# Rebalancing of Pool and vector-engine work between the propagation hops and the rank-gather stage: residual add, accumulator clear, node indices and their semaphores

A Trainium2 kernel in raw Bass, reviewed for correctness before it was run.

## The reference

~~~python
import numpy as np
import jax
import jax.numpy as jnp
def _softmax(x, axis=-1):
    return jax.nn.softmax(x, axis=axis)
def _gelu(x):
    return jax.nn.gelu(x, approximate=True)
def _silu(x):
    return jax.nn.silu(x)
def _sigmoid(x):
    return jax.nn.sigmoid(x)
def _layernorm(x, axis=-1, eps=1e-05):
    m = jnp.mean(x, axis=axis, keepdims=True)
    v = jnp.var(x, axis=axis, keepdims=True)
    return (x - m) / jnp.sqrt(v + eps)
def _scatter_add(tgt, idx, src, axis=0):
    return tgt.at[idx].add(src)
def _segment_sum(src, seg, n):
    return jax.ops.segment_sum(src, seg, n)
kernel_name = 'mk_gnn_preln_d2_gnn_r8_07b3c5'
def setup_inputs(seed: int=0):
    np.random.seed(seed)
    _w = jnp.asarray
    def _rec_inputs():
        import jax
        import jax.numpy as jnp
        _gk = jax.random.key(seed)
        x = -0.000202 + 1 * jax.random.normal(jax.random.fold_in(_gk, 1), (12500, 64), jnp.float32)
        src = jax.random.randint(jax.random.fold_in(_gk, 2), (400000,), 0, 12500, jnp.int32)
        dst = jax.random.randint(jax.random.fold_in(_gk, 3), (400000,), 0, 12500, jnp.int32)
        _o = jnp.argsort(dst, stable=True)
        src = src[_o]
        dst = dst[_o]
        edge_attr_32 = jax.random.uniform(jax.random.fold_in(_gk, 12), (400000, 32), jnp.float32, 0.0, 1)
        edge_weight = jax.random.uniform(jax.random.fold_in(_gk, 14), (400000,), jnp.float32, 0.0, 1)
        return (x, src, dst, edge_attr_32, edge_weight)
    x, src, dst, edge_attr_32, edge_weight = _rec_inputs()
    def _L0_gnn_setup():
        import jax, jax.numpy as jnp
        import numpy as np
        N_NODES = 12500
        N_EDGES = 400000
        D_FEAT = 64
        K_HOPS = 3
        key = jax.random.key(seed)
        k1, k2, k3, k4 = jax.random.split(key, 4)
        x = jax.random.normal(k1, (N_NODES, D_FEAT), dtype=jnp.float32)
        edge_weight = jax.random.uniform(k2, (N_EDGES,), dtype=jnp.float32)
        src = jax.random.randint(k3, (N_EDGES,), 0, N_NODES, dtype=jnp.int32)
        dst = jax.random.randint(k4, (N_EDGES,), 0, N_NODES, dtype=jnp.int32)
        return {'x': x, 'edge_weight': edge_weight, 'src': src, 'dst': dst}
    _L0_gnn_all = _L0_gnn_setup()
    _L0_gnn_in = {k: v for k, v in _L0_gnn_all.items() if k in ()}
    del _L0_gnn_all
    def _L1_gnn_setup():
        import jax, jax.numpy as jnp
        import numpy as np
        N_NODES = 6250
        N_EDGES = 100000
        C = 64
        EDGE_DIM = 32
        Z_DIM = 2 * C + EDGE_DIM
        key = jax.random.key(seed)
        ks = jax.random.split(key, 10)
        s = 1.0 / np.sqrt(Z_DIM)
        sm = 1.0 / np.sqrt(C)
        return {'x': jax.random.normal(ks[0], (N_NODES, C), dtype=jnp.float32), 'edge_attr': jax.random.uniform(ks[1], (N_EDGES, EDGE_DIM), dtype=jnp.float32), 'Wf': jax.random.uniform(ks[2], (Z_DIM, C), minval=-s, maxval=s, dtype=jnp.float32), 'bf': jax.random.uniform(ks[3], (C,), minval=-s, maxval=s, dtype=jnp.float32), 'Ws': jax.random.uniform(ks[4], (Z_DIM, C), minval=-s, maxval=s, dtype=jnp.float32), 'bs': jax.random.uniform(ks[5], (C,), minval=-s, maxval=s, dtype=jnp.float32), 'Wm': jax.random.uniform(ks[6], (C, C), minval=-sm, maxval=sm, dtype=jnp.float32), 'bm': jax.random.uniform(ks[7], (C,), minval=-sm, maxval=sm, dtype=jnp.float32), 'edge_index': jax.random.randint(ks[8], (2, N_EDGES), 0, N_NODES, dtype=jnp.int64) if jax.config.jax_enable_x64 else jax.random.randint(ks[8], (2, N_EDGES), 0, N_NODES, dtype=jnp.int32)}
    _L1_gnn_all = _L1_gnn_setup()
    _L1_gnn_in = {k: v for k, v in _L1_gnn_all.items() if k in ('Wf', 'bf', 'Ws', 'bs', 'Wm', 'bm')}
    del _L1_gnn_all
    return {'x': x, 'src': src, 'dst': dst, 'edge_attr_32': edge_attr_32, 'edge_weight': edge_weight, 'L1_gnn_Wf': _L1_gnn_in['Wf'], 'L1_gnn_bf': _L1_gnn_in['bf'], 'L1_gnn_Ws': _L1_gnn_in['Ws'], 'L1_gnn_bs': _L1_gnn_in['bs'], 'L1_gnn_Wm': _L1_gnn_in['Wm'], 'L1_gnn_bm': _L1_gnn_in['bm']}
def reference(x, src, dst, edge_attr_32, edge_weight, L1_gnn_Wf, L1_gnn_bf, L1_gnn_Ws, L1_gnn_bs, L1_gnn_Wm, L1_gnn_bm):
    import jax
    import jax.numpy as jnp
    def _L0_gnn_ref(x, edge_weight, src, dst):
        import jax, jax.numpy as jnp
        import numpy as np
        N_NODES = 12500
        N_EDGES = 400000
        D_FEAT = 64
        K_HOPS = 3
        h = x
        for _ in range(K_HOPS):
            msg = h[src] * edge_weight[:, None]
            h = jax.ops.segment_sum(msg, dst, num_segments=N_NODES)
        return h
    def _L1_gnn_ref(x, edge_attr, Wf, bf, Ws, bs, Wm, bm, edge_index):
        import jax, jax.numpy as jnp
        import numpy as np
        N_NODES = 6250
        N_EDGES = 100000
        C = 64
        EDGE_DIM = 32
        Z_DIM = 2 * C + EDGE_DIM
        src = edge_index[0]
        dst = edge_index[1]
        z = jnp.concatenate([x[dst], x[src], edge_attr], axis=-1)
        msg = jax.nn.sigmoid(z @ Wf + bf) * jax.nn.softplus(z @ Ws + bs)
        agg = jax.ops.segment_sum(msg, dst, num_segments=x.shape[0])
        h = agg + x
        return jax.nn.relu(h @ Wm + bm)
    edge_index = jnp.stack([src, dst])
    h = jnp.maximum(_layernorm(x, axis=-1), 0.0)
    x = x + _L0_gnn_ref(h, edge_weight, src, dst)
    h = jnp.maximum(_layernorm(x, axis=-1), 0.0)
    x = x + _L1_gnn_ref(h, edge_attr_32, L1_gnn_Wf, L1_gnn_bf, L1_gnn_Ws, L1_gnn_bs, L1_gnn_Wm, L1_gnn_bm, edge_index)
    return x
_drawn_inputs = setup_inputs
def setup_inputs(seed=0):
    import zlib
    import numpy as np
    out = dict(_drawn_inputs(seed))
    spreads = {}
    factors = {'x': 2.999,
     'edge_attr_32': 8.0,
     'L1_gnn_Wf': 8.0,
     'L1_gnn_bf': 54.468,
     'L1_gnn_Ws': 8.0,
     'L1_gnn_bs': 46.254,
     'L1_gnn_Wm': 8.0,
     'L1_gnn_bm': 64.0}
    for name, (base, spread) in spreads.items():
        noise = np.random.default_rng([zlib.crc32(name.encode()), seed]).standard_normal(out[name].shape)
        drawn = base * np.exp(spread * noise) if base else spread * noise
        out[name] = jnp.asarray(drawn.astype(out[name].dtype))
    for name, factor in factors.items():
        out[name] = (out[name] * factor).astype(out[name].dtype)
    return out
~~~

## The kernel before

This version passed the check below.

Parts that the change does not touch are left out, as marked.

~~~python
from contextlib import ExitStack
import concourse.bass as bass
from concourse import mybir
P = 128
F32 = mybir.dt.float32
BF16 = mybir.dt.bfloat16
I32 = mybir.dt.int32
ALU = mybir.AluOpType
ACT = mybir.ActivationFunctionType
AX = mybir.AxisListType
DVE_ENGINE = mybir.EngineType.DVE
SP_ENGINE = mybir.EngineType.SP
POOL_ENGINE = mybir.EngineType.Pool
ACT_ENGINE = mybir.EngineType.Activation
HOPS = 3
GROUP = 5
GROUPS_IN_BODY = 5
SLOTS = 3
CONV_BODY = 10
BATCH = 7
BY_ACT = 3
EPS = 1e-5
def build(nc, x, src_t, dst_t, dst_rows, w_t, attr_t, w_f, w_s, b_f, b_s, w_m, b_m, out):
    NODES, FEAT = x.shape
    TILES = src_t.shape[1]
    EDIM = attr_t.shape[0]
    BODY = GROUP * GROUPS_IN_BODY
    ROUNDS = TILES // BODY
    GROUPS = TILES // GROUP
    NT = -(-NODES // P)
    NT_FULL = NODES // P
    NREST = NODES - NT_FULL * P
    NBATCH = NT // BATCH
    RT = -(-(NODES + P) // (P * BATCH)) * BATCH
    RBATCH = RT // BATCH
    RANKS = RT * P
    F2 = 2 * FEAT
    HALVES = [(0, NT // 2), (NT // 2, NT)]
    chunks = [(a, min(a + 512, TILES)) for a in range(0, TILES, 512)]
    assert dst_t.shape[0] == P and TILES % BODY == 0 and NT % BATCH == 0 and FEAT == 64
    CREDIT = BODY
    CONV_ROUNDS = (GROUPS - 1) // CONV_BODY
    TAIL = range(1, GROUPS - CONV_ROUNDS * CONV_BODY)
    assert CONV_BODY % GROUPS_IN_BODY == 0 and CONV_BODY % 2 == 0
    ctx = ExitStack()
    with ctx:
        def sb(name, shape, dt=F32):
            return ctx.enter_context(nc.sbuf_tensor(name, shape, dt))
        def sem(name):
            return ctx.enter_context(nc.semaphore(name))
        def dram(name, shape, dt=F32):
            return nc.dram_tensor(name, shape, dt, kind="Internal").ap()
# ... lines 53 to 85 left out
        BP = BATCH * P
# ... lines 87 to 100 left out
        Q_WIN = 2 * GROUP * 3 * F2 // 2
# ... lines 102 to 111 left out
        psum = ctx.enter_context(nc.psum_tensor("psum", [P, 8 * 512], F32))
# ... lines 113 to 121 left out
        ROW = 96
# ... lines 123 to 148 left out
        h_ready = sem("h_ready")
        table_ready = sem("table_ready")
        tri_ready = sem("tri_ready")
        flags_ready = sem("flags_ready")
# ... lines 153 to 162 left out
        regs_ready = sem("regs_ready")
        idx_ready = sem("idx_ready")
        gather_done = [sem(f"gather_done_{j}") for j in range(BODY)]
        slot_free = sem("slot_free")
        pick_ready = sem("pick_ready")
        sums_ready = sem("sums_ready")
        sums_added = sem("sums_added")
        staged_by_pool = sem("staged_by_pool")
        staged_by_act = sem("staged_by_act")
        acc_zero = sem("acc_zero")
        turn_done = sem("turn_done")
        turn_copied = sem("turn_copied")
        spread_ready = sem("spread_ready")
        batch_done = sem("batch_done")
        batch_kept = sem("batch_kept")
        residual_done = sem("residual_done")
        node_stored = sem("node_stored")
        node_loaded = sem("node_loaded")
        node_idx_ready = sem("node_idx_ready")
        node_rows = [[sem(f"node_rows_{s}_{m}") for m in range(BATCH)] for s in range(2)]
        node_used = sem("node_used")
        squares_ready = sem("squares_ready")
        centred = sem("centred")
        x_added = sem("x_added")
        q_turned = sem("q_turned")
        q_copied = sem("q_copied")
        q_done = sem("q_done")
        q_kept = sem("q_kept")
        q_stored = sem("q_stored")
        f_staged = sem("f_staged")
        f_turned = sem("f_turned")
        f_copied = sem("f_copied")
        f_done = sem("f_done")
        p_staged = sem("p_staged")
        p_turned = sem("p_turned")
        p_copied = sem("p_copied")
        p_done = sem("p_done")
        p_kept = sem("p_kept")
        p_stored = sem("p_stored")
# ... lines 202 to 222 left out
        def batches(eng, stages, base=0):
            peeled = len(stages) // 2 * 2
            def step(k, o, looped):
                for d, stage_of in enumerate(stages):
                    if looped or 0 <= k - d < NBATCH:
                        stage_of(base + k - d, k - d, (o - d) % 2)
            for k in range(peeled):
                step(k, k, False)
            with eng.Fori(0, (NBATCH - peeled) // 2) as b:
                for s in range(2):
# ... lines 233 to 245 left out
        def _(sp):
            sp.wait_ge(tail_zeroed, 1)
            for n, (a, z1) in enumerate(HALVES):
                z1 = min(z1, NT_FULL)
                sp.dma_start(xs[:, a:z1, :], x[a * P:z1 * P].rearrange("(k p) f -> p k f", p=P)).then_inc(x_half[n], 16)
            sp.dma_start(xs[0:NREST, NT_FULL, :], x[NT_FULL * P:NODES]).then_inc(x_half[1], 16)
            sp.dma_start(src[:, 0:TILES], src_t).then_inc(src_loaded, 16)
            sp.dma_start(src[:, TILES:TILES + BODY], src_t[:, 0:BODY]).then_inc(src_loaded, 16)
# ... lines 254 to 261 left out
            for n, (a, z1) in enumerate(HALVES):
                sp.wait_ge(h_ready, n + 1)
                sp.dma_start(h_table_v[:, a:z1, :], h[:, a:z1, :]).then_inc(table_ready, 8 * NBATCH)
            sp.wait_ge(base_ready, 1)
            sp.dma_start(base_dram.rearrange("t o -> o t"), base_row).then_inc(base_stored, 16)
# ... lines 267 to 272 left out
            with sp.Fori(0, HOPS) as hop:
                with sp.Fori(0, NBATCH) as b:
                    sp.wait_ge(batch_kept, hop * NBATCH + b + (CREDIT + 1))
                    sp.dma_start(h_table_v[:, bass.ds(b * BATCH, BATCH), :],
                                 h[:, bass.ds(b * BATCH, BATCH), :]).then_inc(table_ready, 16)
            sp.wait_ge(batch_kept, CREDIT + HOPS * NBATCH)
            sp.dma_start(node_dram.rearrange("r o -> o r"), acc[FEAT:FEAT + 1, :]).then_inc(node_stored, 16)
            sp.wait_ge(node_stored, 16)
            sp.dma_start(node_f[:, :], node_dram.rearrange("(p j) o -> p (j o)", p=P)).then_inc(node_loaded, 16)
            sp.wait_ge(table_ready, 16 * NBATCH * (HOPS + 1))
            for n, (a, z1) in enumerate(HALVES):
                sp.wait_ge(h_ready, n + 3)
                sp.dma_start(h_table_v[:, a:z1, :], h[:, a:z1, :]).then_inc(table_ready, 8 * NBATCH)
            def store_parts(b):
                sp.wait_ge(q_kept, b + (CREDIT + 1))
                sp.dma_start(rank_v[:, bass.ds(b * BATCH, BATCH), :, :], parts_out).then_inc(q_stored, 16)
            with sp.Fori(0, NBATCH) as b:
                sp.wait_ge(p_kept, b + (CREDIT + 1))
                sp.dma_start(src_table_v[:, bass.ds(b * BATCH, BATCH), :], rows_out[0]).then_inc(p_stored, 16)
                store_parts(b)
            for b in range(NBATCH, RBATCH):
                store_parts(b)
            sp.wait_ge(q_stored, 16 * (CREDIT + RBATCH))
            def load_group(g, s):
# ... lines 297 to 299 left out
                sp.wait_ge(z_done, g + (CREDIT - 1))
                sp.dma_start(attr[:, s, :], attr_t[:, bass.ds(g * (GROUP * P), GROUP * P)]).then_inc(group_loaded[s], 16)
                for j in range(GROUP):
                    sp.dma_start(q_win[:, s, j, :], dst_by_rank[bass.ds(ranks[j], P), :]).then_inc(group_loaded[s], 16)
            with sp.Fori(0, GROUPS // 2) as i:
                for s in range(2):
# ... lines 306 to 322 left out
            sp.wait_ge(out_stored[1], 16 * (CREDIT + NBATCH // 2 + 1))
        @block.gpsimd
        def _(pool):
            nc.gpsimd.iota(iota_i[:, :], pattern=[[1, P]], base=0, channel_multiplier=0).then_inc(consts_made, 1)
            nc.gpsimd.iota(part_i[:, :], pattern=[[0, 1]], base=0, channel_multiplier=1).then_inc(consts_made, 1)
            nc.gpsimd.iota(nbase_i[:, :], pattern=[[P, NT]], base=0, channel_multiplier=0).then_inc(consts_made, 1)
            def gather(out_ap, table, index, done):
                pool.indirect_dma_start(out=out_ap, out_offset=None, in_=table,
                                        in_offset=bass.IndirectOffsetOnAxis(ap=index, axis=0)).then_inc(done, 16)
            def gather_group(phase, i, q, table, width):
                g = (phase * ROUNDS + i) * GROUPS_IN_BODY + q
                pool.wait_ge(idx_ready, g + 1)
                pool.wait_ge(slot_free, g * GROUP + GROUP)
                pool.sem_inc(pool_passed, 1)
                for j in range(GROUP):
                    k = q * GROUP + j
                    gather(gathered[:, k, 0:width], table, idx[:, k:k + 1], gather_done[k])
            def stage_batch(n, k, s):
                stage_windows(POOL_ENGINE, nc.gpsimd.tensor_copy, k, s, range(BY_ACT, BATCH),
                              lambda: pool.wait_ge(turn_done, n + (CREDIT - 1)), staged_by_pool)
            def gather_hop(hop, first_round):
                with pool.Fori(first_round, ROUNDS) as i:
                    for q in range(GROUPS_IN_BODY):
                        gather_group(hop, i, q, h_table, FEAT)
                pool.wait_ge(sums_added, (hop + 1) * TILES + CREDIT)
                pool.wait_ge(first_loaded, 16)
                pool.sem_inc(pool_passed, 1)
                batches(pool, [stage_batch], hop * NBATCH)
            pool.wait_ge(table_ready, 16 * NBATCH)
            for q in range(GROUPS_IN_BODY):
                gather_group(0, 0, q, h_table, FEAT)
            pool.wait_ge(at_ready, 1)
            pool.wait_ge(base_stored, 16)
            gather(dst_at, dst_rows, small_i[0:NT, 0:1], at_gathered)
            gather(small[0:NT, 0:1], base_dram, small_i[0:NT, 0:1], at_gathered)
            gather_hop(0, 1)
            with pool.Fori(1, HOPS) as hop:
                pool.wait_ge(table_ready, (hop + 1) * (16 * NBATCH))
                pool.sem_inc(pool_passed, 1)
                gather_hop(hop, 0)
            pool.wait_ge(table_ready, 16 * NBATCH * (HOPS + 1))
            for a, z1 in HALVES:
                nc.gpsimd.tensor_tensor(xs[:, a:z1, :], xs[:, a:z1, :], h[:, a:z1, :], ALU.add).then_inc(x_added, 1)
            pool.wait_ge(table_ready, 16 * NBATCH * (HOPS + 2))
            def gather_ranks(b, s):
                pool.wait_ge(node_idx_ready, b + 1)
                pool.wait_ge(node_used, b + (CREDIT - 1))
                pool.sem_inc(pool_passed, 1)
                for m in range(BATCH):
                    gather(node_rows_at[:, s, m, :], h_table, node_idx[:, s, m:m + 1], node_rows[s][m])
            with pool.Fori(0, NBATCH // 2) as b:
                for s in range(2):
                    gather_ranks(b * 2 + s, s)
            for b in range(NBATCH, RBATCH):
                gather_ranks(b, b % 2)
            pool.wait_ge(p_stored, 16 * (CREDIT + NBATCH))
            with pool.Fori(0, ROUNDS) as i:
                for q in range(GROUPS_IN_BODY):
                    gather_group(HOPS, i, q, src_table, F2)
            pool.wait_ge(sums_added, (HOPS + 1) * TILES + CREDIT)
            batches(pool, [stage_batch], HOPS * NBATCH)
            def stage_rows(n, k, s):
                pool.wait_ge(f_turned, n + (CREDIT - 1))
                nc.gpsimd.tensor_copy(stage[s][:, :, 0:FEAT], h[:, bass.ds(n * BATCH, BATCH), :]).then_inc(f_staged, 1)
            pool.wait_ge(batch_kept, CREDIT + (HOPS + 1) * NBATCH)
            batches(pool, [stage_rows])
        @block.scalar
        def _(act):
# ... lines 391 to 399 left out
            def std(n):
                a, z1 = HALVES[(n - 1) % 2]
                act.wait_ge(centred, n)
                nc.scalar.activation(squares[n % 2][:, 0:z1 - a, :], h[:, a:z1, :], ACT.Square).then_inc(squares_ready, 1)
# ... lines 404 to 415 left out
            def scale_group(phase, i, q):
# ... lines 417 to 419 left out
                act.wait_ge(sums_ready, g * GROUP + (CREDIT - GROUP))
                nc.scalar.copy(msg[:, q % SLOTS, :, FEAT], first_dst[:, bass.ds(t, GROUP)])
                for j in range(GROUP):
                    k = q * GROUP + j
                    act.wait_ge(gather_done[k], r * 16 + 16)
                    nc.scalar.activation(msg[:, q % SLOTS, j, 0:FEAT], gathered[:, k, 0:FEAT], ACT.Copy,
                                         scale=w[:, bass.ds(t + j, 1)]).then_inc(slot_free, 1)
            def stage_batch(n, k, s):
                stage_windows(ACT_ENGINE, nc.scalar.copy, k, s, range(BY_ACT),
# ... lines 429 to 432 left out
            def keep_batch(n, k, s):
                act.wait_ge(batch_done, n + (CREDIT + 1))
                nc.scalar.copy(h[:, bass.ds(k * BATCH, BATCH), :], ps_b[s][:, :, 0:FEAT]).then_inc(batch_kept, 1)
            act.wait_ge(w_loaded, 16)
            act.wait_ge(flags_ready, 2)
            with act.Fori(0, HOPS) as hop:
                with act.Fori(0, ROUNDS) as i:
                    for q in range(GROUPS_IN_BODY):
                        scale_group(hop, i, q)
                act.wait_ge(sums_added, (hop + 1) * TILES + CREDIT)
                act.wait_ge(first_loaded, 16)
                act.sem_inc(act_passed, 1)
                batches(act, [stage_batch, copy_turned, keep_batch], hop * NBATCH)
            std(3)
            std(4)
            act.wait_ge(h_ready, 4)
            act.wait_ge(residual_done, 1)
            def copy_node_rows(b):
                act.wait_ge(q_turned, b + 1)
                nc.scalar.copy(turned[1][0:FEAT, :, :], ps_a[1][0:FEAT, :, :]).then_inc(q_copied, 1)
            with act.Fori(0, NBATCH) as b:
                act.wait_ge(p_turned, b + CREDIT)
                nc.scalar.copy(p_stage[:, :, 0:FEAT], h[:, bass.ds(b * BATCH, BATCH), :]).then_inc(p_staged, 1)
                act.wait_ge(p_turned, b + (CREDIT + 1))
                nc.scalar.copy(turned[0][0:FEAT, :, :], ps_a[0][0:FEAT, :, :]).then_inc(p_copied, 1)
                copy_node_rows(b)
            for b in range(NBATCH, RBATCH):
                copy_node_rows(b)
            def turn_pick(g):
                act.wait_ge(pick_turned, g + 1)
                nc.scalar.copy(pick_t, ps_turn).then_inc(pick_t_ready, 1)
            def gate_of(g):
                act.wait_ge(gate_arg, g + 1)
                nc.scalar.activation(lg[:, :, 0:FEAT], lg[:, :, 0:FEAT], ACT.Exp).then_inc(gate_ready, 1)
            def log_terms(g, s):
                act.wait_ge(z_ready, g + 1)
                nc.scalar.activation(e, zs[s], ACT.Abs).then_inc(act_steps, 1)
# ... lines 470 to 486 left out
            conv_step(0, 0)
            with act.Fori(0, CONV_ROUNDS) as i:
                for o in range(1, CONV_BODY + 1):
                    conv_step(i, o)
            for o in TAIL:
                conv_step(CONV_ROUNDS, o)
            act.wait_ge(sums_added, (HOPS + 1) * TILES + CREDIT)
            batches(act, [stage_batch, copy_turned], HOPS * NBATCH)
            act.wait_ge(residual_done, 2)
            def copy_rows(n, k, s):
                act.wait_ge(f_turned, n + (CREDIT + 1))
                nc.scalar.copy(turned[s][0:FEAT, :, :], ps_a[s][0:FEAT, :, :]).then_inc(f_copied, 1)
            batches(act, [copy_rows])
        @block.tensor
        def _(pe):
            pe.sem_inc(sums_ready, CREDIT)
            pe.sem_inc(p_turned, CREDIT)
            pe.sem_inc(z_done, CREDIT)
            pe.sem_inc(node_used, CREDIT)
            pe.sem_inc(turn_done, CREDIT)
            pe.sem_inc(batch_done, CREDIT)
            pe.sem_inc(f_turned, CREDIT)
            pe.wait_ge(tri_ready, 1)
            pe.wait_ge(flags_ready, 1)
            for n, (a, z1) in enumerate(chunks):
                pe.matmul(psum[:, n * 512:n * 512 + z1 - a], tri[:, :], is_first[:, a:z1],
                          start=True, stop=True).then_inc(rel_turned, 1)
            for n, (a, z1) in enumerate(chunks):
                pe.wait_ge(rel_copied, n + 1)
                if a == 0:
                    pe.matmul(psum[0:1, 0:1], ident[:, 0:1], is_first[:, 0:1], start=True, stop=True)
                    pe.matmul(psum[0:1, 1:z1], ident[:, 0:1], is_first[:, 1:z1], start=True, stop=False)
                    pe.matmul(psum[0:1, 1:z1], tri[:, P - 1:P], is_first[:, 0:z1 - 1],
                              start=False, stop=True).then_inc(rel_turned, 1)
                else:
                    to = psum[0:1, n * 512:n * 512 + z1 - a]
                    pe.matmul(to, ident[:, 0:1], is_first[:, a:z1], start=True, stop=False)
# ... lines 524 to 540 left out
            def spread_batch(n, k, s):
                pe.wait_ge(spread_ready, n + 1)
                pe.wait_ge(batch_kept, n + (CREDIT - 1))
                for m in range(BATCH):
                    mm = pe.matmul(ps_b[s][:, m, 0:FEAT], spread[s][:, m, :], turned[s][:, m, 0:FEAT], start=True, stop=True)
                mm.then_inc(batch_done, 1)
            with pe.Fori(0, HOPS) as hop:
                with pe.Fori(0, ROUNDS) as i:
                    for q in range(GROUPS_IN_BODY):
# ... lines 550 to 554 left out
                for m in range(BATCH):
                    mm = pe.transpose(ps_a[0][0:FEAT, m, :], p_stage[:, m, 0:FEAT], ident[:, :])
                mm.then_inc(p_turned, 1)
            def turn_ranks(i, s):
                for m in range(BATCH):
                    pe.wait_ge(node_rows[s][m], i * 16 + 16)
                pe.sem_inc(pe_passed, 1)
                for m in range(BATCH):
                    mm = pe.transpose(ps_a[1][0:FEAT, m, :], node_rows_at[:, s, m, :], ident[:, :])
                mm.then_inc(q_turned, 1)
            def project_nodes(b):
                pe.wait_ge(p_copied, b + 1)
                pe.wait_ge(p_kept, b + CREDIT)
                for m in range(BATCH):
                    mm = pe.matmul(ps_b[0][:, m, :], turned[0][0:FEAT, m, :], w_src[:, :], start=True, stop=True)
                mm.then_inc(p_done, 1)
            def project_ranks(b):
                pe.wait_ge(q_copied, b + 1)
                pe.sem_inc(node_used, 1)
                pe.wait_ge(q_kept, b + CREDIT)
                for m in range(BATCH):
                    mm = pe.matmul(ps_b[1][:, m, :], turned[1][0:FEAT + 1, m, :], w_dst[:, :], start=True, stop=True)
                mm.then_inc(q_done, 1)
            pe.wait_ge(weights_loaded, 16 * 10)
            pe.wait_ge(residual_done, 1)
            with pe.Fori(0, NBATCH // 2) as i:
                for s in range(2):
                    turn_nodes(i * 2 + s)
                    turn_ranks(i, s)
                    project_nodes(i * 2 + s)
                    project_ranks(i * 2 + s)
            for b in range(NBATCH, RBATCH):
                turn_ranks(b // 2, b % 2)
                project_ranks(b)
            pe.wait_ge(p_kept, CREDIT + NBATCH)
            pe.wait_ge(q_kept, CREDIT + RBATCH)
            PHASE0 = HOPS * TILES
            def turn_picks(i, o):
                g = i * CONV_BODY + o
# ... lines 594 to 630 left out
            for o in TAIL:
                conv_step(CONV_ROUNDS, o)
            batches(pe, [turn_batch, spread_batch], HOPS * NBATCH)
            def turn_rows(n, k, s):
                pe.wait_ge(f_staged, n + 1)
# ... lines 636 to 647 left out
        def _(dve):
            v = nc.vector
            count = [0]
            def step(ins):
                count[0] += 1
                ins.then_inc(dve_chain, 1)
                dve.wait_ge(dve_chain, count[0])
            v.memset(xs[:, NT_FULL, :], 0.0).then_inc(tail_zeroed, 1)
            dve.sem_inc(sums_added, CREDIT)
            dve.sem_inc(p_kept, CREDIT)
            dve.sem_inc(q_kept, CREDIT)
            dve.sem_inc(batch_kept, CREDIT)
            dve.sem_inc(z_read, CREDIT)
            dve.sem_inc(msg_ready, CREDIT)
            dve.sem_inc(f_kept, CREDIT)
            step(v.memset(dst_before[0:1, 0:1], -1))
            step(v.memset(eps[:, :], EPS))
            dve.wait_ge(consts_made, 3)
            step(v.tensor_copy(iota[:, :], iota_i[:, :]))
            step(v.tensor_copy(part[:, 0:1], part_i[:, :]))
            step(v.tensor_copy(nbase[:, :], nbase_i[:, :]))
            step(v.tensor_scalar(part[:, 1:2], part[:, 0:1], 1.0, None, ALU.is_ge))
            step(v.tensor_scalar(part[:, 2:3], part[:, 0:1], float(P), None, ALU.mult))
            step(v.tensor_scalar(ident[:, :], iota[:, :], part[:, 0:1], None, ALU.is_equal))
            v.tensor_scalar(tri[:, :], iota[:, :], part[:, 0:1], part[:, 1:2], ALU.is_ge, ALU.mult).then_inc(tri_ready, 1)
            def layer_norm(n):
                for half, (a, z1) in enumerate(HALVES):
                    mean, hh = stats[:, 0, a:z1], h[:, a:z1, :]
                    if n == 0:
                        dve.wait_ge(x_half[half], 16 * (half + 1))
                    else:
                        dve.wait_ge(x_added, half + 1)
                    step(v.tensor_reduce(mean, xs[:, a:z1, :], AX.X, ALU.add))
                    step(v.tensor_scalar(mean, mean, 1.0 / FEAT, None, ALU.mult))
                    v.tensor_tensor(hh, xs[:, a:z1, :], mean.unsqueeze(2).to_broadcast([P, z1 - a, FEAT]),
                                    ALU.subtract).then_inc(centred, 1)
                for half, (a, z1) in enumerate(HALVES):
                    hh = h[:, a:z1, :]
                    dve.wait_ge(squares_ready, 2 * n + half + 1)
                    v.tensor_reduce(stats[:, 1, a:z1], squares[(half + 1) % 2][:, 0:z1 - a, :], AX.X, ALU.add).then_inc(var_ready, 1)
                    dve.wait_ge(std_ready, 2 * n + half + 1)
                    step(v.reciprocal(stats[:, 3, a:z1], stats[:, 2, a:z1]))
                    v.scalar_tensor_tensor(out=hh, in0=hh, scalar=0.0,
                                           in1=stats[:, 3, a:z1].unsqueeze(2).to_broadcast([P, z1 - a, FEAT]),
                                           op0=ALU.max, op1=ALU.mult).then_inc(h_ready, 1)
            layer_norm(0)
            dve.wait_ge(src_loaded, 32)
            v.tensor_copy(idx[:, :], src[:, 0:BODY]).then_inc(idx_ready, GROUPS_IN_BODY)
            dve.wait_ge(dst_loaded, 48)
            v.tensor_tensor(is_first, dst_now, dst_before, ALU.not_equal).then_inc(flags_ready, 1)
# ... lines 698 to 701 left out
            dve.wait_ge(rel_turned, 2 * len(chunks))
            step(v.tensor_scalar(is_last_below, last_dst, part[0:NT, 2:3], None, ALU.is_lt))
            step(v.tensor_reduce(small[0:NT, 1:2], is_last_below, AX.X, ALU.add))
            step(v.tensor_scalar(small[0:NT, 1:2], small[0:NT, 1:2], float(TILES - 1), None, ALU.min))
            v.tensor_copy(small_i[0:NT, 0:1], small[0:NT, 1:2]).then_inc(at_ready, 1)
            step(v.memset(ones_row, 1.0))
            dve.wait_ge(steps_ready, len(chunks))
            v.tensor_tensor_scan(base_row, ones_row, steps_row, -1.0, ALU.mult, ALU.add).then_inc(base_ready, 1)
            dve.wait_ge(base_ready, 1)
            v.tensor_copy(base_regs.rearrange("o (g e) -> o g e", e=8)[:, :, 0:GROUP],
                          base_row.rearrange("o (g e) -> o g e", e=GROUP)).then_inc(regs_ready, 1)
            dve.wait_ge(at_gathered, 32)
            step(v.tensor_scalar(below, dst_at, part[0:NT, 2:3], None, ALU.is_lt))
            step(v.tensor_tensor(differs[:, 1:P], dst_at[:, 1:P], dst_at[:, 0:P - 1], ALU.not_equal))
            step(v.memset(differs[:, 0:1], 1.0))
            step(v.tensor_tensor(below, below, differs, ALU.mult))
            step(v.tensor_reduce(small[0:NT, 2:3], below, AX.X, ALU.add))
            step(v.tensor_tensor(small[0:NT, 3:4], small[0:NT, 2:3], small[0:NT, 0:1], ALU.add))
            v.tensor_copy(small_i[0:NT, 1:2], small[0:NT, 3:4]).then_inc(first_ready, 1)
            dve.wait_ge(first_ready, 1)
            def next_indices(t, q):
                v.tensor_copy(idx[:, q * GROUP:(q + 1) * GROUP],
                              src[:, bass.ds(t + BODY, GROUP)]).then_inc(idx_ready, 1)
            def make_pick(g, s, j):
                v.tensor_scalar(pick[:, s, j, :], iota[:, :], rel[:, bass.ds(g * GROUP + j, 1)], None,
                                ALU.is_equal).then_inc(pick_ready, 1)
            def load_bases(g):
                _, ranks = nc.values_load_multi_w_load_instructions(
                    base_regs[:, bass.ds(g * 8, GROUP)], engines=[DVE_ENGINE],
                    min_val=0, max_val=RANKS - P,
                    skip_runtime_bounds_check_because="ranks are below the number of nodes")
                return ranks
            def add_sums(n0, ranks, rows, ps_sum, between):
                dve.wait_ge(sums_ready, n0 + (CREDIT + GROUP))
                for j in range(GROUP):
                    dve.wait_ge(sums_added, n0 + (CREDIT + j))
                    to = acc[0:rows, bass.ds(ranks[j], P)]
                    v.tensor_tensor(to, to, ps_sum[0:rows, j, :], ALU.add).then_inc(sums_added, 1)
                    between(j)
            def make_spread(n, k, s):
                dve.wait_ge(turn_copied, n + 1)
                dve.wait_ge(batch_done, n + (CREDIT - 1))
                for m in range(BATCH):
                    ins = v.tensor_scalar(spread[s][:, m, :], iota[:, :], nbase[:, bass.ds(k * BATCH + m, 1)],
                                          turned[s][:, m, FEAT:FEAT + 1], ALU.add, ALU.is_equal)
                ins.then_inc(spread_ready, 1)
            def hop_step(hop, i, q):
                g = i * GROUPS_IN_BODY + q
                def ahead(j):
                    if not isinstance(i, int) or g + 1 < GROUPS:
                        make_pick(g + 1, (q + 1) % GROUPS_IN_BODY, j)
                add_sums(hop * TILES + g * GROUP, load_bases(g), FEAT + 1, ps_sums[q % SLOTS], ahead)
                next_indices(g * GROUP, q)
            dve.wait_ge(rel_copied, len(chunks))
            with dve.Fori(0, HOPS) as hop:
                v.memset(acc[0:FEAT + 1, :], 0.0).then_inc(acc_zero, 1)
                dve.wait_ge(acc_zero, hop + 1)
                dve.sem_inc(dve_passed, 1)
                for j in range(GROUP):
                    make_pick(0, 0, j)
                with dve.Fori(0, ROUNDS - 1) as i:
                    for q in range(GROUPS_IN_BODY):
                        hop_step(hop, i, q)
                for q in range(GROUPS_IN_BODY):
                    hop_step(hop, ROUNDS - 1, q)
                batches(dve, [make_spread], hop * NBATCH)
                dve.wait_ge(turn_done, (hop + 1) * NBATCH + CREDIT)
            dve.wait_ge(table_ready, 16 * NBATCH * (HOPS + 1))
            layer_norm(1)
            dve.wait_ge(h_ready, 4)
            step(v.memset(turned[0][FEAT:FEAT + 1, :, :], 1.0))
            v.memset(turned[1][FEAT:FEAT + 1, :, :], 1.0).then_inc(residual_done, 1)
            dve.wait_ge(node_loaded, 16)
            step(v.tensor_copy(node_i[:, :], node_f[:, :]))
            def keep_products(b):
                dve.wait_ge(p_done, b + 1)
                dve.wait_ge(p_stored, b * 16 + 16 * CREDIT)
                v.tensor_copy(rows_out[0], ps_b[0]).then_inc(p_kept, 1)
            def keep_parts(b):
                dve.wait_ge(q_done, b + 1)
                dve.wait_ge(q_stored, b * 16 + 16 * CREDIT)
                k = b * 3
                v.tensor_copy(parts_out[:, :, 0, :], ps_b[1]).then_inc(split_steps, 1)
                dve.wait_ge(split_steps, k + 1)
                v.tensor_tensor(rest, ps_b[1], parts_out[:, :, 0, :], ALU.subtract).then_inc(split_steps, 1)
                dve.wait_ge(split_steps, k + 2)
                v.tensor_copy(parts_out[:, :, 1, :], rest).then_inc(split_steps, 1)
                dve.wait_ge(split_steps, k + 3)
                v.tensor_tensor(parts_out[:, :, 2, :], rest, parts_out[:, :, 1, :], ALU.subtract).then_inc(q_kept, 1)
            def next_nodes(b, s):
                dve.wait_ge(node_used, b + (CREDIT - 1))
                v.tensor_copy(node_idx[:, s, :], node_i[:, bass.ds(b * BATCH, BATCH)]).then_inc(node_idx_ready, 1)
            next_nodes(0, 0)
            v.memset(acc[0:FEAT, :], 0.0).then_inc(acc_zero, 1)
            with dve.Fori(0, NBATCH // 2) as i:
                for s in range(2):
                    next_nodes(i * 2 + s + 1, 1 - s)
                    keep_products(i * 2 + s)
                    keep_parts(i * 2 + s)
            for b in range(NBATCH, RBATCH):
                if b > NBATCH:
                    next_nodes(b, b % 2)
                keep_parts(b)
            dve.wait_ge(p_stored, 16 * (CREDIT + NBATCH))
            dve.wait_ge(q_stored, 16 * (CREDIT + RBATCH))
            dve.wait_ge(acc_zero, HOPS + 1)
            def edge_sum(i, o):
                g, q = i * CONV_BODY + o, o % GROUPS_IN_BODY
                dve.wait_ge(z_done, g + (CREDIT + 1))
                for j in range(GROUP):
                    dve.wait_ge(gather_done[q * GROUP + j],
                                i * (16 * CONV_BODY // GROUPS_IN_BODY) + 16 * (o // GROUPS_IN_BODY + HOPS * ROUNDS + 1))
                v.tensor_tensor(zs[o % 2], ps_z, gathered[:, q * GROUP:(q + 1) * GROUP, :], ALU.add).then_inc(z_ready, 1)
                dve.wait_ge(z_ready, g + 1)
                dve.sem_inc(slot_free, GROUP)
                dve.sem_inc(z_read, 1)
            def log_sums(g, z):
                dve.wait_ge(logs_ready, g + 1)
                v.scalar_tensor_tensor(out=lg[:, :, 0:FEAT], in0=z[:, :, 0:FEAT], scalar=0.0, in1=lg[:, :, 0:FEAT],
                                       op0=ALU.min, op1=ALU.subtract).then_inc(gate_arg, 1)
                v.scalar_tensor_tensor(out=lg[:, :, FEAT:F2], in0=z[:, :, FEAT:F2], scalar=0.0, in1=lg[:, :, FEAT:F2],
                                       op0=ALU.max, op1=ALU.add).then_inc(soft_ready, 1)
            def messages(g, s):
                dve.wait_ge(gate_ready, g + 1)
                dve.wait_ge(soft_ready, g + 1)
                v.tensor_tensor(msg[:, s, :, 0:FEAT], lg[:, :, 0:FEAT], lg[:, :, FEAT:F2], ALU.mult).then_inc(msg_ready, 1)
            def conv_step(i, o):
# ... lines 829 to 841 left out
                if looped or g:
                    add_sums(g * GROUP + (HOPS * TILES - GROUP), ranks, FEAT, ps_sums[(o - 1) % 2], ahead)
                else:
                    for j in range(GROUP):
                        ahead(j)
# ... lines 847 to 856 left out
            add_sums((GROUPS - 1) * GROUP + HOPS * TILES, load_bases(GROUPS - 1), FEAT, ps_sums[(GROUPS - 1) % 2], lambda j: None)
            dve.wait_ge(sums_added, (HOPS + 1) * TILES + CREDIT)
            def add_batch(n, k, s):
                dve.wait_ge(batch_done, n + (CREDIT + 1))
                to = h[:, bass.ds(k * BATCH, BATCH), :]
                v.tensor_tensor(to, to, ps_b[s][:, :, 0:FEAT], ALU.add).then_inc(batch_kept, 1)
            batches(dve, [make_spread, add_batch], HOPS * NBATCH)
            dve.wait_ge(batch_kept, CREDIT + (HOPS + 1) * NBATCH)
            step(v.memset(turned[0][FEAT:FEAT + 1, :, :], 1.0))
            v.memset(turned[1][FEAT:FEAT + 1, :, :], 1.0).then_inc(residual_done, 1)
            def result(n, k, s):
                dve.wait_ge(f_done, n + 1)
                dve.wait_ge(out_stored[s], (n - s) * 8 + 16 * CREDIT)
                v.scalar_tensor_tensor(out=rows_out[s][:, :, 0:FEAT], in0=ps_b[s][:, :, 0:FEAT], scalar=0.0,
                                       in1=xs[:, bass.ds(n * BATCH, BATCH), :],
                                       op0=ALU.max, op1=ALU.add).then_inc(f_kept, 1)
            batches(dve, [result])
def kernel(x, src, dst, edge_attr_32, edge_weight, L1_gnn_Wf, L1_gnn_bf, L1_gnn_Ws, L1_gnn_bs, L1_gnn_Wm, L1_gnn_bm):
# ... lines 875 to 894 left out
    args = [nc.dram_tensor(name, a.shape, mybir.dt.from_np(a.dtype), kind="ExternalInput").ap()
            for name, a in arrays.items()]
    out = nc.dram_tensor("out", arrays["x"].shape, F32, kind="ExternalOutput").ap()
# ... lines 898 to 901 left out
~~~

## The change

After the third hop, the residual add `xs += h` is split so that the vector engine adds the first half while Pool adds the second. Both start as soon as the last batch is in `h`, without waiting for its store to DRAM. Pool also takes over clearing `acc[0:FEAT, :]` and copying `node_idx` for its own rank gathers, which frees the vector engine for the projections. The separate `node_used` credit goes away, and `q_turned` now carries the credit that frees a row slot.

~~~diff
--- before.py
+++ after.py
@@ -177,11 +177,11 @@
         batch_kept = sem("batch_kept")
         residual_done = sem("residual_done")
         node_stored = sem("node_stored")
         node_loaded = sem("node_loaded")
+        nodes_ready = sem("nodes_ready")
         node_idx_ready = sem("node_idx_ready")
         node_rows = [[sem(f"node_rows_{s}_{m}") for m in range(BATCH)] for s in range(2)]
-        node_used = sem("node_used")
         squares_ready = sem("squares_ready")
         centred = sem("centred")
         x_added = sem("x_added")
         q_turned = sem("q_turned")
@@ -359,15 +359,18 @@
             with pool.Fori(1, HOPS) as hop:
                 pool.wait_ge(table_ready, (hop + 1) * (16 * NBATCH))
                 pool.sem_inc(pool_passed, 1)
                 gather_hop(hop, 0)
-            pool.wait_ge(table_ready, 16 * NBATCH * (HOPS + 1))
-            for a, z1 in HALVES:
-                nc.gpsimd.tensor_tensor(xs[:, a:z1, :], xs[:, a:z1, :], h[:, a:z1, :], ALU.add).then_inc(x_added, 1)
+            pool.wait_ge(batch_kept, CREDIT + HOPS * NBATCH)
+            a, z1 = HALVES[1]
+            nc.gpsimd.tensor_tensor(xs[:, a:z1, :], xs[:, a:z1, :], h[:, a:z1, :], ALU.add).then_inc(x_added, 1)
+            nc.gpsimd.memset(acc[0:FEAT, :], 0.0).then_inc(acc_zero, 1)
             pool.wait_ge(table_ready, 16 * NBATCH * (HOPS + 2))
+            pool.wait_ge(nodes_ready, 1)
             def gather_ranks(b, s):
+                pool.wait_ge(q_turned, b + (CREDIT - 1))
+                nc.gpsimd.tensor_copy(node_idx[:, s, :], node_i[:, bass.ds(b * BATCH, BATCH)]).then_inc(node_idx_ready, 1)
                 pool.wait_ge(node_idx_ready, b + 1)
-                pool.wait_ge(node_used, b + (CREDIT - 1))
                 pool.sem_inc(pool_passed, 1)
                 for m in range(BATCH):
                     gather(node_rows_at[:, s, m, :], h_table, node_idx[:, s, m:m + 1], node_rows[s][m])
             with pool.Fori(0, NBATCH // 2) as b:
@@ -447,9 +450,9 @@
             std(4)
             act.wait_ge(h_ready, 4)
             act.wait_ge(residual_done, 1)
             def copy_node_rows(b):
-                act.wait_ge(q_turned, b + 1)
+                act.wait_ge(q_turned, b + (CREDIT + 1))
                 nc.scalar.copy(turned[1][0:FEAT, :, :], ps_a[1][0:FEAT, :, :]).then_inc(q_copied, 1)
             with act.Fori(0, NBATCH) as b:
                 act.wait_ge(p_turned, b + CREDIT)
                 nc.scalar.copy(p_stage[:, :, 0:FEAT], h[:, bass.ds(b * BATCH, BATCH), :]).then_inc(p_staged, 1)
@@ -501,9 +504,9 @@
         def _(pe):
             pe.sem_inc(sums_ready, CREDIT)
             pe.sem_inc(p_turned, CREDIT)
             pe.sem_inc(z_done, CREDIT)
-            pe.sem_inc(node_used, CREDIT)
+            pe.sem_inc(q_turned, CREDIT)
             pe.sem_inc(turn_done, CREDIT)
             pe.sem_inc(batch_done, CREDIT)
             pe.sem_inc(f_turned, CREDIT)
             pe.wait_ge(tri_ready, 1)
@@ -569,9 +572,8 @@
                     mm = pe.matmul(ps_b[0][:, m, :], turned[0][0:FEAT, m, :], w_src[:, :], start=True, stop=True)
                 mm.then_inc(p_done, 1)
             def project_ranks(b):
                 pe.wait_ge(q_copied, b + 1)
-                pe.sem_inc(node_used, 1)
                 pe.wait_ge(q_kept, b + CREDIT)
                 for m in range(BATCH):
                     mm = pe.matmul(ps_b[1][:, m, :], turned[1][0:FEAT + 1, m, :], w_dst[:, :], start=True, stop=True)
                 mm.then_inc(q_done, 1)
@@ -674,10 +676,10 @@
                 for half, (a, z1) in enumerate(HALVES):
                     mean, hh = stats[:, 0, a:z1], h[:, a:z1, :]
                     if n == 0:
                         dve.wait_ge(x_half[half], 16 * (half + 1))
-                    else:
-                        dve.wait_ge(x_added, half + 1)
+                    elif half == 1:
+                        dve.wait_ge(x_added, 1)
                     step(v.tensor_reduce(mean, xs[:, a:z1, :], AX.X, ALU.add))
                     step(v.tensor_scalar(mean, mean, 1.0 / FEAT, None, ALU.mult))
                     v.tensor_tensor(hh, xs[:, a:z1, :], mean.unsqueeze(2).to_broadcast([P, z1 - a, FEAT]),
                                     ALU.subtract).then_inc(centred, 1)
@@ -765,15 +767,18 @@
                 for q in range(GROUPS_IN_BODY):
                     hop_step(hop, ROUNDS - 1, q)
                 batches(dve, [make_spread], hop * NBATCH)
                 dve.wait_ge(turn_done, (hop + 1) * NBATCH + CREDIT)
+            dve.wait_ge(batch_kept, CREDIT + HOPS * NBATCH)
+            a, z1 = HALVES[0]
+            step(v.tensor_tensor(xs[:, a:z1, :], xs[:, a:z1, :], h[:, a:z1, :], ALU.add))
             dve.wait_ge(table_ready, 16 * NBATCH * (HOPS + 1))
             layer_norm(1)
             dve.wait_ge(h_ready, 4)
             step(v.memset(turned[0][FEAT:FEAT + 1, :, :], 1.0))
             v.memset(turned[1][FEAT:FEAT + 1, :, :], 1.0).then_inc(residual_done, 1)
             dve.wait_ge(node_loaded, 16)
-            step(v.tensor_copy(node_i[:, :], node_f[:, :]))
+            v.tensor_copy(node_i[:, :], node_f[:, :]).then_inc(nodes_ready, 1)
             def keep_products(b):
                 dve.wait_ge(p_done, b + 1)
                 dve.wait_ge(p_stored, b * 16 + 16 * CREDIT)
                 v.tensor_copy(rows_out[0], ps_b[0]).then_inc(p_kept, 1)
@@ -787,21 +792,13 @@
                 dve.wait_ge(split_steps, k + 2)
                 v.tensor_copy(parts_out[:, :, 1, :], rest).then_inc(split_steps, 1)
                 dve.wait_ge(split_steps, k + 3)
                 v.tensor_tensor(parts_out[:, :, 2, :], rest, parts_out[:, :, 1, :], ALU.subtract).then_inc(q_kept, 1)
-            def next_nodes(b, s):
-                dve.wait_ge(node_used, b + (CREDIT - 1))
-                v.tensor_copy(node_idx[:, s, :], node_i[:, bass.ds(b * BATCH, BATCH)]).then_inc(node_idx_ready, 1)
-            next_nodes(0, 0)
-            v.memset(acc[0:FEAT, :], 0.0).then_inc(acc_zero, 1)
             with dve.Fori(0, NBATCH // 2) as i:
                 for s in range(2):
-                    next_nodes(i * 2 + s + 1, 1 - s)
                     keep_products(i * 2 + s)
                     keep_parts(i * 2 + s)
             for b in range(NBATCH, RBATCH):
-                if b > NBATCH:
-                    next_nodes(b, b % 2)
                 keep_parts(b)
             dve.wait_ge(p_stored, 16 * (CREDIT + NBATCH))
             dve.wait_ge(q_stored, 16 * (CREDIT + RBATCH))
             dve.wait_ge(acc_zero, HOPS + 1)
~~~

## The check

The check is the build for the chip, then a run in the instruction-level simulator with its race detector on. The run must end, and the outputs must be finite and agree with the reference within bounds. The ways it can end:

A. it passes
B. a data race: two accesses to the same memory (SBUF, PSUM or DRAM) that nothing orders, a PSUM bank conflict among them
C. a semaphore race: a wait that different increments can meet, or an increment or clear that is not ordered with a wait and can change what the wait sees
D. deadlock or hang: instructions wait on each other for ever, whether the build finds the cycle, the simulator stops, or the run times out
E. NaN or inf turns up in an output or on the way
F. wrong values: finite, but they differ from the reference by more than the check allows
G. a read of memory that was never written or still holds another tile's data, or an access out of bounds
H. the build refuses the kernel: no space, an operand or instruction that the hardware rules do not allow, or a check of the builder such as low-precision accumulation
I. the chip stops the program with an error

## The review, before the run

Sizes: NODES 12500, NT 98, NBATCH 14, RBATCH 15, RT 105, CREDIT 25, HALVES (0,49) and (49,98).

**Clearing `acc`.** This is the riskiest move, because the memset now runs much earlier.
- The last readers of rows 0..63 are the `stage_windows` copies of hop 3 on ACT and Pool. Pool waits `batch_kept, CREDIT + HOPS * NBATCH` = 67. That count needs every `keep_batch`, hence every spread, turn and staged window.
- The vector engine's hop additions come before staging, through `sums_added`.
- SP may still be reading `acc[FEAT:FEAT + 1, :]` for `node_dram`. That is partition 64, and the memset covers 0..63.
- An overlay sharing `acc` columns on all partitions in this window would already have raced with that SP read in the passing version.
- The next writer is the convolution's `add_sums`, behind `dve.wait_ge(acc_zero, HOPS + 1)`: three vector increments plus one from Pool.
- Pool's increment cannot satisfy the in-loop `acc_zero, hop + 1` early. It follows `batch_kept` = 67, which follows the vector engine's `make_spread` of hop 3, which follows that wait.

**Residual add and `h`.**
- ACT writes `h` in `keep_batch`, and both adders wait for 67.
- SP may still be storing `h`, but the adds only read it. The first overwrite of `h` is in `layer_norm(1)`, and `dve.wait_ge(table_ready, 16 * NBATCH * (HOPS + 1))` still stands before it.
- Half 0 is added by the vector engine inside `step`, which waits for completion before `tensor_reduce` reads it.
- Half 1 is added by Pool. `layer_norm(1)` waits `x_added, 1` before reading that half of `xs` and overwriting that half of `h`. One increment meets one wait, and the halves are disjoint.

**`q_turned`.**
- PE adds 25 at its start, then 1 per `turn_ranks`, ending at 40.
- ACT waits `b + (CREDIT + 1)`: 26 for b=0 and 40 for b=14. Both are exact.
- Pool waits `b + (CREDIT - 1)`: 24 and 25 pass at once. b=2 needs 26, so batch 0 is turned. b=14 needs 38, so batches 0..12 are turned.
- All increments come from PE in order, the same form as `p_turned`.

**Reuse of `node_idx[:, s, :]` and `node_rows_at[:, s]`.**
- Batch b overwrites what batch b-2 used. `turn_ranks` of b-2 waits all seven `node_rows[s][m]` before transposing, and its last transpose increments `q_turned`.
- Index reads, gather writes and transpose reads of b-2 have therefore finished. The old detour through `q_copied` was not needed for these buffers.
- `turned[1]` and `ps_a[1]` keep their old order through `q_copied` and PE program order.

**Index copy on Pool.**
- `node_i` is written by the vector engine with `nodes_ready`, which Pool waits on before its loop.
- The Trainium skill's GPSIMD Engine Reference warns that consecutive Pool instructions are not ordered across cores. Here `pool.wait_ge(node_idx_ready, b + 1)` stands between copy and gathers; Pool makes 15 increments for 15 waits.
- The slice for b=14 is columns 98..104, inside RT. The int32 node numbers are far below 2^24, so the copy is exact.

**Deadlock.**
- Pool's half add needs only `batch_kept`. `layer_norm(1)` needs that add, and SP's final `h` stores need the layer norm.
- Pool's `table_ready` wait of 1120 needs those stores. `nodes_ready` needs `node_loaded`, which SP issues before its own `table_ready` wait.
- PE's first `turn_ranks` needs Pool, which for b=0 and b=1 needs nothing further from PE. No cycle found.
- In `project_ranks`, removing the `node_used` increment leaves two adjacent waits, as `project_nodes` already has.

**Build and numerics.**
- The semaphore count is unchanged, and no new operand is in PSUM.
- The additions are the same fp32 additions.
- The vector step counter stays consistent, because both the added and the removed `step` are outside loops.
- Every written region still gets written before it is read.

The place that deserves the least trust is the early `acc` clear. Its safety rests on the long chain behind `batch_kept` and on the partition split from SP's row read. Both hold. A wait on `x_added` at 2 in the left-out code would hang, but nothing shown suggests one.

Chances: A 0.91, B 0.03, C 0.02, D 0.015, E 0.003, F 0.01, G 0.004, H 0.006, I 0.002.

Forecast: A.

## The result

The version passed the check.

## Why

The version passed, so the build, the ordering, the semaphores and the values held in that run. The version before it passed the same check. The slips below are reasoned from the code and are not run.

**Early clear of `acc`.** Pool clears rows 0 to 63 behind `pool.wait_ge(batch_kept, CREDIT + HOPS * NBATCH)`. CREDIT is 25, HOPS is 3 and NBATCH is 14, so the wait needs 67. That count is reached only when the last `keep_batch` of hop 3 is done. Behind that copy stand the spread, the turn and the staging that read `acc`.

SP may still be reading `acc[FEAT:FEAT + 1, :]`, but that is partition 64, outside the clear. `nc.gpsimd.memset(acc[0:FEAT + 1, :], 0.0)` would have put the clear and SP's row read on the same bytes with no order between them.

On the later side, the convolution's sums stand behind `dve.wait_ge(acc_zero, HOPS + 1)`. The four increments are three from the hop loop and one from Pool.

**Residual add.** Both halves follow `batch_kept` at 67. The vector engine's half is inside `step`, which waits for completion before the reduction. Pool's half is one increment against `dve.wait_ge(x_added, 1)`. Leaving the old `half + 1` there would ask for 2 from a semaphore that reaches 1. DVE would then wait for ever.

The layer norm overwrites `h` only after `dve.wait_ge(table_ready, 16 * NBATCH * (HOPS + 1))`, when SP's hop stores have landed. Dropping that wait would set those stores against the write.

**Credit on `q_turned`.** PE starts it at 25, and 15 calls of `turn_ranks` bring it to 40. ACT waits for `b + (CREDIT + 1)`, which runs from 26 to 40. With the old `b + 1`, every wait from 1 to 15 would be met by the initial 25. ACT would then copy `ps_a[1]` with nothing ordering it after the transposes.

Pool waits for `b + (CREDIT - 1)`. Batches 0 and 1 pass on 24 and 25. Batch 2 needs 26, which means batch 0 has been turned. With `CREDIT - 2`, batch 2 would pass at 25 and could overwrite slot 0 while batch 0 still used it.

**Indices.** `nodes_ready` orders the vector engine's `node_i` before Pool's copy. `pool.wait_ge(node_idx_ready, b + 1)` orders that copy before the gathers. A slot is rewritten only after its earlier transposes. Those transposes followed all seven `node_rows[s][m]` waits.

**No cycle.** Pool's first two rank batches need no `turn_ranks` from PE. Pool's residual half needs only `batch_kept`.

**Not settled.** The pass does not show which single wait the run depended on. It also does not show whether the rebalancing saves time.

## On a chip

The pass says nothing of the time saved. By the Trainium skill's page "SBUF — State Buffer", a vector instruction with two SBUF inputs and a Pool instruction that reads SBUF contend for a port pair under an exclusive lock, so the two residual halves may not overlap on a chip (not run).

## The review in hindsight

The forecast was right. Two steps decided it. One was the chain from `batch_kept` at 67 back through spread, turn and staging to the last readers of `acc`, together with the partition split from SP's row read. The other was the count of `q_turned` from 25 to 40 against both of its waiters.

One argument has a gap: "An overlay sharing `acc` columns on all partitions in this window would already have raced with that SP read in the passing version." It holds for buffers written with no order after SP's row read, such as `squares`. It does not cover `node_f`, which SP loads after `sp.wait_ge(node_stored, 16)`.

In the version before, the clear came after `node_f` had been copied to `node_i`. Here the clear has no order with that load. Had `node_f` shared bytes with rows 0 to 63 of `acc`, the old version could have been clean and this one not. The allocation of `node_f` is in the lines left out, so the missing step was to name it as an open point; the pass shows no such conflict.

The remark that a wait on `x_added` at 2 would hang was a sound open point, and the run's completion closes it.

## What to carry to other kernels

When an fp32 clear in SBUF is moved earlier, list every access by another engine or a DMA that used to come before it and now may not, and find for each a wait or an explicit drain, or show that the two share no bytes. When a semaphore takes over a credit, shift every existing waiter by that credit and count the first trip, the first reuse and the last trip. When an index copy moves onto Pool beside the gathers that read it, keep a semaphore wait between the two.
